# A change to a kernel

A Trainium2 kernel in Tile. Each change is traced through the code before it is run; then its result is given, and at the end why.

## The inputs

The reference program's inputs, by name, type and shape:

~~~text
x: float32 [32, 64, 256]
ctx_2048: float32 [32, 64, 256]
mask_BxS2_bk0: bool [32, 64]
L0_attn_Wq: float32 [256, 256]
L0_attn_bq: float32 [256]
L0_attn_Wk: float32 [256, 64]
L0_attn_bk: float32 [64]
L0_attn_Wv: float32 [256, 64]
L0_attn_bv: float32 [64]
L0_attn_Wo: float32 [256, 256]
L0_attn_bo: float32 [256]
L0_attn_alpha: float32 [16]
L0_xattn_gamma: float32 []
L0_ffn_Wr: float32 [8, 256]
L0_ffn_Wg: float32 [8, 176, 256]
L0_ffn_Wu: float32 [8, 176, 256]
L0_ffn_Wd: float32 [8, 256, 176]
L0_ffn_Wsg: float32 [352, 256]
L0_ffn_Wsu: float32 [352, 256]
L0_ffn_Wsd: float32 [256, 352]
L1_attn_W_in: float32 [1288, 256]
L1_attn_conv_w: float32 [768, 4]
L1_attn_conv_b: float32 [768]
L1_attn_dt_bias: float32 [8]
L1_attn_A_log: float32 [8]
L1_attn_D: float32 [8]
L1_attn_norm_weight: float32 [512]
L1_attn_W_out: float32 [256, 512]
L1_xattn_norm_w: float32 [256]
L1_xattn_wq: float32 [256, 256]
L1_xattn_wk: float32 [256, 256]
L1_xattn_wv: float32 [256, 256]
L1_xattn_wo: float32 [256, 256]
L1_xattn_wg: float32 [256, 256]
L1_ffn_gate_w: float32 [8, 256]
L1_ffn_w1: float32 [704, 256]
L1_ffn_w3: float32 [704, 256]
L1_ffn_w2: float32 [256, 704]
L1_ffn_a1: float32 [8, 16, 256]
L1_ffn_b1: float32 [8, 704, 16]
L1_ffn_a3: float32 [8, 16, 256]
L1_ffn_b3: float32 [8, 704, 16]
L1_ffn_a2: float32 [8, 16, 704]
L1_ffn_b2: float32 [8, 256, 16]
~~~

## The kernel

This version passes the check below. Parts that the changes do not touch are left out, as marked.

~~~python
import math
from contextlib import ExitStack, nullcontext
import numpy as np
import concourse.bass as bass
import concourse.tile as tile
from concourse import mybir
from concourse._compat import with_exitstack
F32 = mybir.dt.float32
F32R = mybir.dt.float32r
U8 = mybir.dt.uint8
I32 = mybir.dt.int32
AF = mybir.ActivationFunctionType
ALU = mybir.AluOpType
AX = mybir.AxisListType
PSUM = bass.MemoryType.PSUM
DRAM = bass.MemoryType.DRAM
MUL, ADD, SUB, MAX, MIN = ALU.mult, ALU.add, ALU.subtract, ALU.max, ALU.min
P = 128
B, S, D = 32, 64, 256
NT = B * S // P
NB = 4
TPB = NT // NB
BT = TPB * P
NEG = -1.0e30
LN_EPS = 1e-5
E0, F0, FS0 = 8, 176, 352
EF = E0 * F0
FT = EF + FS0
NSC = (FS0 + P - 1) // P
NS = (2 * NT * P + E0 * (P - 1)) // P
HF = F0 // 2
F1 = 704
NF1 = (F1 + P - 1) // P
_OFF, C_W = {}, 0
for _n, _w in (
    ("cos", 16), ("sin", 8), ("nsin", 8), ("caus", 64), ("hm", 8), ("gm", 4), ("ones2", 32),
    ("tri", 64), ("after", P), ("id", P), ("lt", 64), ("selA", P), ("selB", P),
    ("mA", 1), ("mB", 1), ("jm", 4), ("two", P), ("ahead", 64), ("selb", P),
):
    _OFF[_n] = (C_W, C_W + _w)
    C_W += _w
def _bc(ap, axis, n):
    ap = ap.unsqueeze(axis)
# ... lines 44 to 76 stand in the diff
R3 = 1, 5, 11, 12, 13, 14, 15
A3P = 2
NR5 = 2
D6 = 2
@with_exitstack
def decoder_kernel(ctx: ExitStack, tc: tile.TileContext, a, out):
    nc = tc.nc
    mm = nc.tensor.matmul
    tt = nc.vector.tensor_tensor
    gtt = nc.gpsimd.tensor_tensor
    const = ctx.enter_context(tc.tile_pool(name="const", bufs=1))
    res = ctx.enter_context(tc.tile_pool(name="res", bufs=1))
    sm = ctx.enter_context(tc.tile_pool(name="sm", bufs=3))
    dram = ctx.enter_context(tc.tile_pool(name="dram", bufs=1, space=DRAM))
    banks = {}
    def use_psum(phase, name, **bufs):
        banks.clear()
        for tag, n in bufs.items():
            banks[tag] = phase.enter_context(
                tc.tile_pool(name=f"{name}{tag}", bufs=n, space=PSUM)
            )
    def ps1(name, tag="s"):
        return banks[tag].tile([P, 512], F32, tag=tag, name=name)
    def ps2(name, tag="d"):
        return banks[tag].tile([P, 2, 512], F32, tag=tag, name=name)
    def split(hi, lo, src, hi_engine=nc.gpsimd, lo_engine=nc.gpsimd):
        if hi_engine is nc.scalar:
            nc.scalar.copy(hi, src)
        else:
            hi_engine.tensor_copy(hi, src)
        lo_engine.tensor_tensor(lo, src, hi, SUB)
    def fetch(parts, src, stage, lo_engine=nc.gpsimd, scale=None):
        shape = list(src.shape)
        s = stage[0:shape[0], 0:int(np.prod(shape[1:]))]
        if len(shape) == 3:
            s = s.rearrange("p (k n) -> p k n", k=shape[1])
        nc.sync.dma_start(out=s, in_=src)
        if scale is not None:
            scale(s)
        split(*parts, s, nc.scalar, lo_engine)
    def mm3(o, terms, start=True, stop=True, again=False):
        n = len(terms)
        for k, ((lh, ll), (rh, rl)) in enumerate(terms):
            for f, (x, y) in enumerate(((ll, rh), (lh, rl), (lh, rh))):
                mm(
# ... lines 122 to 130 left out
    def rsqrt_of(dst, src, eps, scale=1.0):
        nc.scalar.activation(dst, src, AF.Ln, bias=eps, scale=scale)
        nc.scalar.activation(dst, dst, AF.Exp, scale=-0.5)
# ... lines 134 to 136 left out
    K = {n: cst[:, lo:hi] for n, (lo, hi) in _OFF.items()}
    ident, hmask, tri = K["id"], K["hm"], K["tri"]
    def exact(pool, n):
        t = pool.tile([P, P], F32R, name=n + "r")
        nc.scalar.copy(t, K[n])
        return t
    def spread(name, w, pool):
        n = a[w].shape[0]
# ... lines 145 to 154 left out
    xTh = [res.tile([P, 2, BT], F32R, name=f"xTh{i}") for i in range(NB)]
    xTl = [res.tile([P, 2, BT], F32R, name=f"xTl{i}") for i in range(NB)]
    def xT_of(blk, k, s=slice(None)):
        return xTh[blk][:, k, s], xTl[blk][:, k, s]
    def halves(w, *idx):
        return w[0][idx], w[1][idx]
    def ln_stats(t, mv):
        st = sm.tile([P, 6], F32, name="ln_st")
        nc.vector.bn_stats(st, t)
        nc.vector.bn_aggr(mv, st)
    def ln_apply(i, t, mean, rstd):
        nc.vector.tensor_scalar(xt[i], t, mean, rstd, SUB, MUL)
    def transpose_x(i):
        blk, j = divmod(i, TPB)
# ... lines 169 to 176 left out
        tt(xTl[blk][:, :, j * P:(j + 1) * P], v, h, SUB)
    def layernorm(i, t, transposed=True, on_act=False):
        mv = sm.tile([P, 2], F32, name="ln_mv")
        ln_stats(t, mv)
        yield
        rs = sm.tile([P, 1], F32, name="ln_rs")
        rsqrt_of(rs, mv[:, 1:2], eps_ln)
        yield
        if on_act:
            nm = sm.tile([P, 1], F32, name="ln_nm")
# ... lines 187 to 191 left out
        if transposed:
            yield
            yield from transpose_x(i)
    def rsqrt_newton(dst, v, n):
        half = sm.tile([P, n], I32, name="rq_half")
        nc.vector.tensor_scalar(half, v.bitcast(I32), 1, None, ALU.arith_shift_right)
        nc.vector.tensor_scalar(dst.bitcast(I32), half, -1.0, float(0x5F3759DF), MUL, ADD)
        u = sm.tile([P, n], F32, name="rq_u")
        for _ in range(3):
            nc.vector.scalar_tensor_tensor(u, dst, -0.5, dst, MUL, MUL)
            tt(u, u, v, MUL)
            last = nc.vector.scalar_tensor_tensor(dst, u, 1.5, dst, ADD, MUL)
        return last
    def layernorm_block(blk, ts, transposed=True, order=None):
        mv = sm.tile([P, TPB, 2], F32, name="ln_mv4")
        with tc.issue_after(order.pop()) if order else nullcontext():
# ... lines 208 to 210 left out
        rs = sm.tile([P, TPB], F32, name="ln_rs4")
        v = sm.tile([P, TPB], F32, name="ln_v4")
        nc.vector.tensor_scalar(v, mv[:, :, 1], LN_EPS, None, ADD)
        last = rsqrt_newton(rs, v, TPB)
        if order is not None:
            order.append(last.ins)
        for j in range(TPB):
            ln_apply(blk * TPB + j, ts[j], mv[:, j, 0:1], rs[:, j:j + 1])
            yield
            if transposed:
                yield from transpose_x(blk * TPB + j)
    def ranks(pool, scratch, sc, n):
        gt, eq = scratch.rearrange("p (a n e j) -> a p n e j", a=2, e=8, j=8)
        of_j = _bc(sc, 2, 8)
        of_e = _bc(sc, 3, 8)
        tt(gt, of_j, of_e, ALU.is_gt)
        tt(eq, of_j, of_e, ALU.is_equal)
        tt(eq, eq, _bc(K["lt"].rearrange("p (e j) -> p e j", e=8), 1, n), MUL)
        tt(gt, gt, eq, ADD)
        rk = pool.tile([P, n, 8], F32, name="rk")
        nc.vector.tensor_reduce(rk, gt, AX.X, ADD)
        return rk
    def router_logits(pool, stage, blk, wr):
        pl = ps1("pl")
        mm3(pl[0:8, :], [(halves(wr, slice(None), k), xT_of(blk, k)) for k in range(2)])
        lt = stage()[0:8]
        nc.scalar.copy(lt, pl[0:8, :])
        yield
        pt = ps1("plt")
        for j in range(TPB):
            nc.tensor.transpose(pt[:, 8 * j:8 * j + 8], lt[:, j * P:(j + 1) * P], ident[0:8, 0:8])
        lg = pool.tile([P, TPB, 8], F32, name="lg")
        nc.vector.tensor_copy(lg, pt[:, 0:8 * TPB].rearrange("p (j e) -> p j e", e=8))
        yield
        return lg
# ... lines 246 to 252 stand in the diff
    w2p = layer0.enter_context(tc.tile_pool(name="w2p", bufs=1))
    cps, cms, xss = [], [], []
    def planes(pool):
        n = len(cps)
        cps.append((w1p if n < 2 else pool).tile([P, 4, 4, D], F32R, name=f"cp{n}", bufs=1))
        cms.append(pool.tile([P, 2, 4, 4, 32], F32, name=f"cm{n}", bufs=1))
        xss.append(pool.tile([P, 4, D], F32R, name=f"xs{n}", bufs=1))
    def init2(n):
        cp, cm, xs = cps[n], cms[n], xss[n]
        nc.gpsimd.memset(xs[96:128].bitcast(F32), 0.0)
        nc.gpsimd.memset(cm, 0.0)
        for j in range(4):
            c = (24 + j) % 27
            nc.gpsimd.memset(cm[:, :, :, j, c:c + 1], 1.0)
        yield
        for j in range(4):
            nc.gpsimd.memset(cp[0:96, :, j].bitcast(F32), 0.0)
            yield
        for j in range(4):
            nc.vector.tensor_copy(
                cp[96:128, :, j], _bc(_bc(K["jm"][96:128, j:j + 1], 1, 4), 3, D)[:, :, 0]
            )
            yield
    def copy2(n):
        nc.sync.dma_start(out=xss[n][96:128].bitcast(F32), in_=xss[0][96:128].bitcast(F32))
        nc.sync.dma_start(out=cms[n], in_=cms[0])
        nc.sync.dma_start(out=cps[n].bitcast(F32), in_=cps[0].bitcast(F32))
    dcs = [dram.tile([P, 8, 3, D], F32, name=f"dc{n}") for n in range(2)]
    def stack_context(pool, n, dq):
        parts = [pool.tile([P, D], F32R, name=f"c{k}", bufs=1) for k in "hl"]
        fetch(
            parts,
            a["ctx"][n * 1024:(n + 1) * 1024, :]
            .rearrange("(p d) q -> p d q", d=8)[:, dq, :],
            pool.tile([P, D], F32, name="cn", bufs=1),
        )
        for c, v in enumerate((parts[0], parts[0], parts[1])):
            nc.sync.dma_start(out=dcs[n][:, dq, c, :], in_=v.bitcast(F32))
    def rows2(i, pool):
        xh, xl = (pool.tile([P, D], F32R, name="x2" + k, tag="c" + k, bufs=1) for k in "hl")
        split(xh, xl, xt[i], nc.scalar)
        dx = dram.tile([P, 3, D], F32, name=f"dx{i}")
        nc.sync.dma_start(out=dx[:, 0:3:2, :], in_=_bc(xh.bitcast(F32), 1, 2))
        nc.sync.dma_start(out=dx[:, 1, :], in_=xl.bitcast(F32))
        nc.sync.dma_start(
            out=xss[i % NR][0:96].bitcast(F32), in_=dx.rearrange("(a r) c q -> (r c) a q", a=4)
        )
    def ctx2(i):
        cp, cm = cps[i % NR], cms[i % NR]
        n, t = divmod(i, 8)
        for j in range(4):
            nc.sync.dma_start(
                out=cp[24 * j:24 * j + 24, :, j].bitcast(F32),
                in_=dcs[n][16 * t:16 * t + 16]
                .rearrange("(a j) d c q -> j (d c) a q", j=4)[j],
            )
        cT = w2p.tile([P, 2, P], F32, name="cT")
        nc.sync.dma_start(
            out=cT,
            in_=a["ctxT"].rearrange("(k p) t -> p k t", p=P)[:, :, i * P:(i + 1) * P],
        )
        for j in range(4):
            nc.gpsimd.tensor_copy(
# ... lines 316 to 326 stand in the diff
            h = w0p.tile([P, 2, n], F32R, name=name + "h")
            lo = w0p.tile([P, 2, n], F32R, name=name + "l")
            for k in range(2):
                fetch((h[:, k], lo[:, k]), src[:, k, :], stage(), lo_engine)
            return h, lo
        def load_xT(blk, at, n, lo_engine):
            f = slice(at, at + n)
            parts = xTh[blk][:, :, f], xTl[blk][:, :, f]
            fetch(
                parts,
                a["xT"].rearrange("(k p) t -> p k t", p=P)[:, :, blk * BT + at:blk * BT + at + n],
                stage(), lo_engine,
# ... lines 339 to 343 left out
        bias = w0p.tile([P, 640], F32R, name="bias")
        nc.gpsimd.memset(bias.bitcast(F32), 0.0)
        for f in (slice(0, 384), slice(384, 640)):
            b0 = stage()[0:1, 0:f.stop - f.start]
            nc.sync.dma_start(out=b0, in_=a["L0_bias"][:, f])
            split(bias[0:1, f], bias[32:33, f], b0, nc.scalar, nc.vector)
        two, idr = exact(w0p, "two"), exact(w0p, "id")
        alpha = spread("alpha", "L0_alpha", w0p)
        load_xT(0, P, P, nc.vector)
        load_x(0)
        caus = w0p.tile([P, 8, S], F32R, name="caus")
        nc.gpsimd.tensor_copy(caus, _bc(K["caus"], 1, 8))
# ... lines 356 to 362 stand in the diff
            nc.gpsimd.memset(t, 0.0)
            vbd.append(t)
        def prepare():
            for i in range(2, TPB):
                load_x(i)
            yield
            for blk in range(1, NB):
                for at in range(0, BT, 2 * P):
                    load_xT(blk, at, 2 * P, nc.vector)
                for i in range(blk * TPB, (blk + 1) * TPB):
# ... lines 373 to 392 stand in the diff
            blk, j = divmod(i, TPB)
            s = slice(j * P, (j + 1) * P)
            pq = ps1("pq")
            mm(pq[:, 0:384], lhsT=two, rhs=bias[:, 0:384], start=True, stop=False)
            mm3(
                pq[:, 0:384], [(xT_of(blk, k, s), halves(wqkv, slice(None), k)) for k in range(2)],
                start=False,
            )
            yield
            vb = [vbd[(2 * i + b) % NV] for b in range(2)]
# ... lines 403 to 412 left out
            rn = sm.tile([P, 20], F32, name="rn")
            nc.vector.tensor_reduce(rn, sq, AX.X, ADD)
            nc.vector.tensor_scalar(rn, rn, 1e-18, None, MAX)
            yield
            nc.scalar.activation(rn, rn, AF.Ln)
            nc.scalar.activation(rn, rn, AF.Exp, scale=0.5)
            yield
            nc.vector.tensor_scalar(rn, rn, 1e-6, None, ADD)
            nc.vector.reciprocal(rn, rn)
            tt(rn[:, 0:16], rn[:, 0:16], alpha, MUL)
            qk = wk.tile([P, 20, 16], F32, name="qk")
            tt(qk, pq[:, 0:320].rearrange("p (h d) -> p h d", d=16), _bc(rn, 2, 16), MUL)
            yield
            ro = wk.tile([P, 20, 16], F32, name="ro")
            tt(ro, qk, _bc(K["cos"], 1, 20), MUL)
            cr = wk.tile([P, 20, 8, 2], F32, name="cr", tag="scr")
            pair = qk.rearrange("p h (d two) -> p h d two", two=2)
            gtt(cr[:, :, :, 0], pair[:, :, :, 1], _bc(K["nsin"], 1, 20), MUL)
            gtt(cr[:, :, :, 1], pair[:, :, :, 0], _bc(K["sin"], 1, 20), MUL)
            yield
            tt(ro, ro, cr.rearrange("p h d two -> p h (d two)"), ADD)
# ... lines 434 to 437 left out
            kv = _bc(ro[:, 16:20, :].rearrange("p g d -> p (g d)"), 1, 2)
# ... lines 439 to 441 left out
            gtt(kx[:, 1], kv, kx[:, 0], SUB)
            gtt(qx[:, :, 1], qv, qx[:, :, 0], SUB)
# ... lines 444 to 465 left out
            gtt(
                kbd.rearrange("p v b g s -> p (v b) g s"),
                _bc(kT.rearrange("p (v s) -> p v s", s=S), 2, 4),
                _bc(_bc(K["gm"], 1, 4), 3, S), MUL,
# ... lines 470 to 472 left out
            for b in range(2):
                psc = ps1("psc")
                mm(psc, lhsT=idr, rhs=caus.rearrange("p h s -> p (h s)"), start=True, stop=False)
                for p in range(2):
                    for v in range(2):
                        mm(
# ... lines 479 to 483 left out
                sc.append(psc.rearrange("p (h s) -> p h s", s=S))
            yield
            pr = wk.tile([P, 2, 8, S], F32, name="pr")
            mx = sm.tile([P, 2, 8], F32, name="mx")
            for b in range(2):
                nc.vector.tensor_reduce(mx[:, b], sc[b], AX.X, MAX)
                tt(pr[:, b], sc[b], _bc(mx[:, b], 2, S), SUB)
            yield
            nc.scalar.activation(pr, pr, AF.Exp)
            yield
            ppt = []
            for b in range(2):
                ppt.append(ps1("ppt"))
# ... lines 497 to 508 left out
            for b in range(2):
                for c in range(4):
                    mm(
# ... lines 512 to 514 left out
            for c in range(4):
                mm(
                    pav[32 * c:32 * c + 32, 256:512],
                    lhsT=K["ones2"], rhs=prT[:, :, c, :], start=True, stop=True,
# ... lines 519 to 522 left out
            nc.scalar.activation(R, R, AF.Exp, scale=-1.0)
# ... lines 524 to 534 left out
            nc.scalar.copy(yh, yf)
            yield
            gtt(yl, yf, yh, SUB)
            yield
            po = ps1("po")
            mm(po[:, 0:D], lhsT=two, rhs=bias[:, 384:640], start=True, stop=False)
            mm3(po[:, 0:D], [
                ((yh[:, n, :], yl[:, n, :]), halves(wo0, slice(None), n)) for n in range(2)
            ], start=False)
            yield
# ... lines 545 to 716 stand in the diff
            for g in range(4):
                for h in range(0, 4, 2):
                    for c in range(2):
                        pS = ps1("pS", "sS")
                        mm(
                            pS, lhsT=xs[0:96, g, c * P:(c + 1) * P],
                            rhs=cp[0:96, g, h:h + 2, :].rearrange("p h q -> p (h q)"),
                            start=True, stop=True,
                        )
                        nc.vector.tensor_reduce(
                            nm[:, c, g, h:h + 2], pS.rearrange("p (h l) -> p h l", h=2),
                            AX.X, MAX, negate=True,
                        )
                    yield
            nmx = wk2.tile([P, 2, 4, 4, 2], F32R, name="nmx")
# ... lines 732 to 738 left out
            ms = wk2.tile([32, D], F32, name="ms", bufs=1)
# ... lines 740 to 744 left out
            for _ in range(G2[1]):
                yield
            pw = ps1("pw", "sW")
            def weigh(es, j):
                for k in range(2):
                    for g in range(4):
                        mm(
# ... lines 752 to 755 left out
            before = None
            for j in range(4):
                es = []
                for g in range(4):
                    pT = ps1("pT", "sT")
                    for k in range(2):
                        mm(
# ... lines 763 to 766 left out
                    e = wk2.tile([P, 2, D], F32, name="e", bufs=NE)
                    nc.scalar.activation(e.rearrange("p k f -> p (k f)"), pT, AF.Exp, scale=isq)
                    es.append(e)
                    if g % 2:
                        yield
                if before is not None:
                    weigh(*before)
                before = (es, j)
            weigh(*before)
            done2.add(i)
            if i + NR < NT:
                ctx2(i + NR)
            ab = wk2.tile([P, 2, D], F32, name="ab")
# ... lines 780 to 782 left out
            for n in range(2):
                mm(pD[:, 0:D], lhsT=K[("selA", "selB")[n]], rhs=ab[:, n], start=n == 0, stop=n == 1)
            rd = wk2.tile([P, D], F32, name="rd", bufs=1)
            nc.scalar.activation(rd, pD[:, 0:D], AF.Ln)
            nc.scalar.activation(rd, rd, AF.Exp, scale=-1.0)
            u = wk2.tile([P, D], F32, name="u2", bufs=1)
            tt(u, pD[:, 0:D], rd, MUL)
            nc.vector.scalar_tensor_tensor(rd, u, 2.0, rd, SUB, MUL)
            o = wk2.tile([P, D], F32, name="o2")
            gtt(o, ab[:, 1], K["mB"].to_broadcast([P, D]), MUL)
            gtt(ab[:, 0], ab[:, 0], K["mA"].to_broadcast([P, D]), MUL)
            gtt(o, o, ab[:, 0], ADD)
            yield
            gtt(o, o, rd, MUL)
            if X2 == 0:
                yield
                nc.vector.scalar_tensor_tensor(xt[i], o, ngamma, xt[i], MUL, ADD)
            else:
                gtt(o, o, ngamma.to_broadcast([P, D]), MUL)
                gtt(xt[i], o, xt[i], ADD)
                yield
            for _ in layernorm(i, xt[i], on_act=X2 == 2):
                yield
# ... lines 806 to 820 stand in the diff
    with ExitStack() as phase:
        w3p = phase.enter_context(tc.tile_pool(name="w3p", bufs=1))
        wk = phase.enter_context(tc.tile_pool(name="p3", bufs=2))
        use_psum(phase, "p3", sA=3, sG=3, s=2)
        gu = [[
            cp.rearrange("p a j q -> p (a j q)")[:, 0:E0 * 2 * F0]
            .rearrange("p (e f) -> p e f", e=E0) for cp in cps[0:2]
        ], both(w3p, "gu1", E0, 2 * F0)]
        wd = [both(w3p, f"wd{c}", E0, D, rows=HF) for c in range(2)]
        def rest3():
            for k in range(2):
                for n, w in enumerate("gu"):
                    src = a[f"L0_{w}"][k * P:(k + 1) * P, 0:EF].rearrange("p (e f) -> p e f", e=E0)
                    for e in (slice(0, 4), slice(4, 8)):
                        fetch(
                            halves(gu[k], slice(None), e, slice(n * F0, (n + 1) * F0)),
                            src[:, e], stage3(),
                        )
                        yield
            src = a["L0_d"][0:EF].rearrange("(e c p) n -> p c e n", c=2, p=HF)
            for c in range(2):
                for e in range(0, E0, 2):
                    e = slice(e, e + 2)
                    fetch(halves(wd[c], slice(None), e), src[:, c, e], stage3(), nc.vector)
                    yield
        begun = set()
        def shared3(blk):
            acc = [ps1("acc3", "sA") for _ in range(2)]
            late = []
            def down(c, m, h):
                for n in range(2):
                    f = slice(n * P, (n + 1) * P)
                    mm3(
                        acc[n], [(halves(w3[c][1], slice(0, m), f), h)],
                        start=c == 0, stop=c == NSC - 1,
                    )
            for c in range(NSC):
                m = size3(c)
                pg = []
                for w in range(2):
                    pg.append(ps1("pg3", "sG"))
                    mm3(pg[w][0:m], [
                        (halves(w3[c][0], slice(None), w, k), xT_of(blk, k)) for k in range(2)
# ... lines 864 to 866 left out
                begun.add(blk)
                sg = wk.tile([P, BT], F32, name="sg")
                nc.scalar.activation(sg[0:m], pg[0][0:m], AF.Silu)
                h = wk.tile([P, BT], F32, name="h")
                tt(h[0:m], pg[1][0:m], sg[0:m], MUL)
                hx = [wk.tile([P, BT], F32R, name=f"h{n}") for n in "hl"]
# ... lines 873 to 876 left out
                late.append((c, m, (hx[0][0:m], hx[1][0:m])))
                if len(late) > 1:
                    down(*late.pop(0))
# ... lines 880 to 882 left out
            dT = [wk.tile([P, BT], F32, name="dT", tag="h") for _ in range(2)]
            for n in range(2):
                nc.scalar.copy(dT[n], acc[n])
            for j in range(TPB):
# ... lines 887 to 892 left out
                tt(t, pt[:, 0:D], t, ADD)
            yield
        words = []
        def slot3(t):
            g = wk.tile([P, D + 1], F32, name="g3", bufs=4)
            nc.gpsimd.indirect_dma_start(
                out=g, out_offset=None, in_=xd,
                in_offset=bass.IndirectOffsetOnAxis(ap=e3["tok"][:, t:t + 1], axis=0),
            )
            if not words:
                words.extend(
                    nc.tensor.value_load(e3["words"][0:1, n:n + 1], min_val=0, max_val=2 ** 24 - 1)
                    for n in range(5)
                )
            e = nc.tensor.compute_val(words[t // 8] // 8 ** (t % 8) % 8)
# ... lines 908 to 912 left out
            xs = [wk.tile([P, 2, P], F32R, name=f"xg{n}") for n in "hl"]
# ... lines 914 to 933 left out
            hs = [wk.tile([HF, 2, P], F32R, name=f"hs{n}") for n in "hl"]
# ... lines 935 to 948 left out
        for _ in rest3():
            pass
        def routing():
            n = 0
            for _ in router3(wk, lambda: wk.tile([P, BT], F32, name="sg"), NB - 1):
# ... lines 954 to 966 left out
        _interleave([slot3(t) for t in range(NS)], W3)
        _interleave([shared3(blk) for blk in range(H3, NB)], 2)
# ... lines 969 to 977 left out
    def load6(c, pool, stage):
# ... lines 979 to 984 left out
        for n in range(2):
            src = a["L1_w13"][n].rearrange("(k p) n -> p k n", p=P)[:, :, f]
            fetch(halves(w13, slice(None), slice(None), n), src, stage(), eng)
            yield
        for n in range(2):
# ... lines 990 to 992 left out
            at = slice(m * n % P, m * n % P + m)
# ... lines 994 to 996 left out
        for w, src in (a2, a["L1_a2"][f, :]), (w2, a["L1_w2"][f, :]):
# ... lines 998 to 1004 left out
    def start6():
        blocks4[-1].close()
        w6e = layer6.enter_context(tc.tile_pool(name="w6e", bufs=1, side="right"))
        def stage():
            return w6e.tile([P, D], F32, name="stg6e")
        wr6, a13 = both(w6e, "wr6", 2, 8), both(w6e, "a13", 2, 2, P)
        sel = w6e.tile([P, 5, P], F32R, name="sel6")
        rT = w6e.tile([P, BT], F32R, name="rT")
        rts = [w6e.tile([P, TPB, 32], F32R, name=f"rt6{n}") for n in range(2)]
        e6.update(wr=wr6, a13=a13, sel=sel, rT=rT, rts=rts)
# ... lines 1015 to 1018 left out
        for n in range(2):
            src = a["L1_a13"][n].rearrange("(k p) n -> p k n", p=P)
# ... lines 1021 to 1029 left out
    def router6(wk, stage, blk):
        lg = yield from router_logits(wk, stage, blk, e6["wr"])
        rt = e6["rts"][blk % 2]
        mx = sm.tile([P, TPB], F32, name="rt_mx")
        nc.vector.tensor_reduce(mx, lg, AX.X, MAX)
        ex = wk.tile([P, TPB, 8], F32, name="rt_ex")
# ... lines 1036 to 1038 left out
        rk = ranks(wk, stage(), lg, TPB)
        yield
        w = wk.tile([P, 2, TPB], F32, name="rt_w")
        for n in range(2):
            oh = rt[:, :, 8 * n:8 * n + 8]
            nc.vector.tensor_scalar(oh, rk, float(n), None, ALU.is_equal)
            g = wk.tile([P, TPB, 8], F32, name="rt_g")
            tt(g, ex, oh, MUL)
            nc.vector.tensor_reduce(w[:, n], g, AX.X, ADD)
        den = wk.tile([P, TPB], F32, name="rt_den")
# ... lines 1049 to 1053 left out
        for _ in range(4):
# ... lines 1055 to 1060 left out
    with ExitStack() as phase:
        w4p = phase.enter_context(tc.tile_pool(name="w4p", bufs=1))
        wk = phase.enter_context(tc.tile_pool(name="p4", bufs=2))
# ... lines 1064 to 1066 left out
            pool = blocks4[n].enter_context(tc.tile_pool(name=f"b4{n}", bufs=1, side="right"))
# ... lines 1068 to 1070 left out
        def load_split4(pool, name, src, k, n, scale=None):
            h = pool.tile([P, k, n], F32R, name=name + "h")
            lo = pool.tile([P, k, n], F32R, name=name + "l")
# ... lines 1074 to 1093 left out
        after, idr = exact(w4p, "after"), exact(w4p, "id")
# ... lines 1095 to 1098 left out
        dax = [w4p.tile([P, NT, 8], F32R, name=f"da{n}") for n in "hl"]
        stage_of, used4, done4 = [0] * NB, set(), set()
        def stage():
            return wk.tile([P, BT], F32, name="scr", bufs=1)
# ... lines 1103 to 1170 left out
        def tile4(i):
# ... lines 1172 to 1174 left out
            ra = [wk.tile([P, 8, S], F32R, name=f"ra{n}", tag="cv", bufs=4) for n in "hl"]
# ... lines 1176 to 1192 left out
            pc = ps1("pc")
            mm(pc, lhsT=idr, rhs=ahead.rearrange("p h l -> p (h l)"), start=True, stop=False)
            for n in range(2):
                mm(
                    pc, lhsT=after, rhs=ra[n].rearrange("p h l -> p (h l)"),
# ... lines 1198 to 1246 left out
            yT = [wk.tile([P, 4, P], F32R, name=f"yT{n}") for n in "hl"]
# ... lines 1248 to 1327 left out
        def tile5(i):
# ... lines 1329 to 1374 left out
            mx = sm.tile([P, 2, 8], F32, name="mx")
# ... lines 1376 to 1420 left out
            yx = [wk.tile([P, 4, P], F32R, name=f"y5{n}", tag=f"yT{n}")[:, 0:2] for n in "hl"]
# ... lines 1422 to 1467 left out
        programs = [tile4(i) for i in range(NT)]
# ... lines 1469 to 1471 left out
        for blk in range(NB):
# ... lines 1473 to 1486 left out
    with ExitStack() as phase:
        w6p = phase.enter_context(tc.tile_pool(name="w6p", bufs=1))
        wk = phase.enter_context(tc.tile_pool(name="p6", bufs=2))
        use_psum(phase, "p6", d=2, sA=2, s=2)
        def stage():
            return wk.tile([P, D], F32, name="stg6")
# ... lines 1493 to 1506 left out
                got[name] = [wk.tile([P, 2, BT], F32R, name=name + n) for n in "hl"]
# ... lines 1508 to 1564 left out
                    x = [wk.tile([P, BT], F32R, name=f"g6{k}{n}") for k in "hl"]
# ... lines 1566 to 1632 left out
            lx = [wk.tile([P, BT], F32R, name=f"g6{k}0") for k in "hl"]
# ... lines 1634 to 1677 left out
        for n, _ in enumerate(prologue6(0, gots[0])):
# ... lines 1679 to 1691 left out
        before = None
        for blk in range(NB):
            main = block6(blk, gots[blk])
            programs = [main]
            if blk == 0:
                programs = [loads, main, *last]
# ... lines 1698 to 1700 left out
def _consts():
    c = np.zeros((P, C_W), np.float32)
    def put(name, v):
        lo, hi = _OFF[name]
# ... lines 1705 to 1734 left out
def _places():
    p = np.arange(P)
    own = [np.tile(p, (P, 1)), p[:, None] < p[None, :], P * np.arange(2 * NT)[None, :] + p[:, None]]
    own.append(np.tile(8 ** np.arange(8), (P, 1)))
# ... lines 1739 to 1799 left out
~~~

## The check

Each version is built for the chip and then run in the instruction-level simulator with its race detector on. The run must end, and the outputs must be finite and agree with the reference within bounds. A version can fail by a data race, a semaphore race, a deadlock, NaN or inf, wrong values, a read of memory that it has not written, or a refusal by the build. The simulator fills memory that was never written with NaN and refuses most reads of bytes that still belong to an earlier tile. Tile gives a tile its slot at its first write; tiles of one tag take their slots in the order in which the code first writes them, while other ready work may be reordered; a deadlock over slots is found when the kernel is built. The race detector takes semaphore waits and drains, with what follows from them, as order. Queue order serves between TensorE's matmuls and transposes, except in the row-tile case below; on another engine it does not order a compute instruction's write after an earlier compute instruction's read, whatever the distance. It also counts as data races, when nothing orders them, two engines on one PSUM bank and 32-partition quadrant, reads included; two matmuls from different row tiles of one tiling mode into one bank and quadrant; and two Pool instructions in which different Q7 cores both read or both write the same 16 partitions, the cores being counted from each operand's start partition. A wait on an engine's compute instruction covers its earlier compute instructions. Most reads of SBUF or PSUM bytes last written under another tensor's name are refused, padding included.

## Change 1, to the kernel above

~~~diff
--- before.py
+++ after.py
@@ -44,33 +44,40 @@
     shape = list(ap.shape)
     shape[axis] = n
     return ap.to_broadcast(shape)
-def _interleave(programs, width, lag=1, aside=()):
-    waiting, running, since, aside = list(programs), [], lag, list(aside)
-    beside = []
-    while waiting or running or aside or beside:
-        if waiting and len(running) < width and (since >= lag or not running):
-            ready, g = waiting[0] if isinstance(waiting[0], tuple) else (None, waiting[0])
-            if ready is None or ready():
-                waiting.pop(0)
-                running.append(g)
-                since = 0
+def _interleave(programs, width, lag=1, aside=(), other=((), 0, 1)):
+    lists = [
+        [list(p), [], w, la, la] for p, w, la in ((programs, width, lag), other)
+    ]
+    aside, beside = list(aside), []
+    while aside or beside or any(x[0] or x[1] for x in lists):
+        for x in lists:
+            waiting, running, w, la, since = x
+            if waiting and len(running) < w and (since >= la or not running):
+                ready, g = waiting[0] if isinstance(waiting[0], tuple) else (None, waiting[0])
+                if ready is None or ready():
+                    waiting.pop(0)
+                    running.append(g)
+                    x[4] = 0
         for x in list(aside):
             if x[0]():
                 aside.remove(x)
                 beside.append(x[1])
-        assert running or beside
-        for some in running, beside:
+        assert beside or any(x[1] for x in lists)
+        for some in [x[1] for x in lists] + [beside]:
             for g in list(some):
                 if next(g, "end") == "end":
                     some.remove(g)
-        since += 1
+        for x in lists:
+            x[4] += 1
 UPTO = 6
-B1, W1, L1 = 2, 6, 2
+B1, W1, L1 = 1, 4, 4
+K1 = 4
+NV = 8
 L4, L5, W5 = 2, 2, 11
 I5 = 9
 A3 = 2
-N2 = 4
-NE = 8
+N2 = 3
+NE = 6
 X2 = 0
 W2, L2, G2 = 5, 8, (4, 4)
 H3, W3, S3 = 2, 7, (1,)
@@ -246,7 +253,7 @@
     def dump():
         for i in range(NT):
             nc.sync.dma_start(out=out[i * P:(i + 1) * P, :], in_=xt[i])
-    N1, NR = 3, N2
+    NR = N2
     under = ctx.enter_context(ExitStack())
     layer0 = ctx.enter_context(ExitStack())
     w1p = under.enter_context(tc.tile_pool(name="w1p", bufs=1))
@@ -316,11 +323,156 @@
                 cm[:, :, :, j, 8 * j:8 * j + 8],
                 cT.rearrange("p k (a j d) -> p k a j d", a=4, j=4)[:, :, :, j],
             )
+    EARLY3 = 3
+    w3, e3 = {}, {}
+    layer3 = ctx.enter_context(ExitStack())
+    xd = dram.tile([2 * NT * P, D + 1], F32, name="xd")
+    by_choice = xd.rearrange("(n i p) d -> p n i d", n=2, p=P)
+    yd = dram.tile([NS * P, D], F32, name="yd")
+    def size3(c):
+        return min(P, FS0 - c * P)
+    def both(pool, name, *shape, rows=P):
+        return [pool.tile([rows, *shape], F32R, name=name + n) for n in "hl"]
+    def load3(c, pool, stage):
+        m = size3(c)
+        f = slice(EF + c * P, EF + c * P + m)
+        gu, wd = both(pool, f"gu{c}", 2, 2, m), both(pool, f"wd{c}", D)
+        w3[c] = gu, wd
+        for n, w in enumerate(("L0_g", "L0_u")):
+            src = a[w].rearrange("(k p) n -> p k n", p=P)[:, :, f]
+            fetch(halves(gu, slice(None), n), src, stage(), nc.vector)
+            yield
+        fetch(halves(wd, slice(0, m)), a["L0_d"][f, :], stage())
+        yield
+    def start3():
+        w3e = layer3.enter_context(tc.tile_pool(name="w3e", bufs=1, side="right"))
+        e3["pool"] = w3e
+        wr = both(w3e, "wr3", 2, 8)
+        oh = w3e.tile([P, 2, NT, 8], F32, name="oh3")
+        wt = w3e.tile([P, 2, NT], F32, name="wt3")
+        sel = w3e.tile([P, NT + 1, 8], F32R, name="sel3")
+        e3.update(wr=wr, oh=oh, wt=wt, sel=sel)
+        nc.gpsimd.memset(sel[:, NT].bitcast(F32), 0.0)
+        places = w3e.tile([P, 2 * P + 2 * NT + 8], F32, name="places")
+        nc.sync.dma_start(out=places, in_=a["places"])
+        for n, lo, hi in (
+            ("iota", 0, P), ("before", P, 2 * P), ("tid", 2 * P, 2 * P + 2 * NT),
+            ("octal", 2 * P + 2 * NT, 2 * P + 2 * NT + 8),
+        ):
+            K[n] = places[:, lo:hi]
+        fetch(wr, a["L0_r"].rearrange("(k p) n -> p k n", p=P), scratch3())
+        yield
+        for c in range(EARLY3):
+            yield from load3(c, w3e, scratch3)
+    def scratch3():
+        return stage3()[:, 0:BT]
+    def stage3():
+        return e3["pool"].tile([P, 4 * F0], F32, name="stg3", bufs=2)
+    def router3(wk, scratch, blk):
+        lg = yield from router_logits(wk, scratch, blk, e3["wr"])
+        mx = wk.tile([P, TPB], F32, name="rt_mx")
+        nc.vector.tensor_reduce(mx, lg, AX.X, MAX)
+        ex = wk.tile([P, TPB, 8], F32, name="rt_ex")
+        tt(ex, lg, _bc(mx, 2, 8), SUB)
+        yield
+        nc.scalar.activation(ex, ex, AF.Exp)
+        yield
+        den = wk.tile([P, TPB], F32, name="rt_den")
+        nc.vector.tensor_reduce(den, ex, AX.X, ADD)
+        nc.vector.reciprocal(den, den)
+        tt(ex, ex, _bc(den, 2, 8), MUL)
+        rk = ranks(wk, scratch(), ex, TPB)
+        i = slice(blk * TPB, (blk + 1) * TPB)
+        nc.vector.tensor_scalar(e3["sel"][:, i], rk, 1.5, None, ALU.is_lt)
+        for n in range(2):
+            oh = e3["oh"][:, n, i]
+            nc.vector.tensor_scalar(oh, rk, float(n), None, ALU.is_equal)
+            g = wk.tile([P, TPB, 8], F32, name="rt_g")
+            tt(g, ex, oh, MUL)
+            nc.vector.tensor_reduce(e3["wt"][:, n, i], g, AX.X, ADD)
+            nc.sync.dma_start(out=by_choice[:, n, i, D], in_=e3["wt"][:, n, i])
+        yield
+    def route3(pool, wk):
+        before = exact(pool, "before")
+        ones = pool.tile([P, P], F32R, name="ones3")
+        nc.gpsimd.memset(ones.bitcast(F32), 1.0)
+        oh, sel = e3["oh"], e3["sel"]
+        pc = ps1("pc3", "sA")[:, 0:(NT + 1) * 8]
+        mm(pc, lhsT=before, rhs=sel.rearrange("p i e -> p (i e)"), start=True, stop=False)
+        for i in range(NT):
+            mm(
+                pc[:, (i + 1) * 8:].rearrange("p (i e) -> p i e", e=8), lhsT=ones,
+                rhs=_bc(sel[:, i], 1, NT - i), start=False, stop=i == NT - 1,
+            )
+        yield
+        n8 = wk.tile([P, 8], I32, name="n8")
+        nc.vector.tensor_scalar(n8, pc[:, NT * 8:], float(P - 1), None, ADD)
+        nc.vector.tensor_scalar(n8, n8, 7, None, ALU.arith_shift_right)
+        nf = wk.tile([P, 8], F32, name="nf")
+        nc.vector.tensor_copy(nf, n8)
+        m8 = wk.tile([P, 8, 8], F32, name="m8", bufs=1)
+        tt(m8, K["lt"].rearrange("p (e j) -> p e j", e=8), _bc(nf, 1, 8), MUL)
+        off = wk.tile([P, 8], F32, name="off")
+        nc.vector.tensor_reduce(off, m8, AX.X, ADD)
+        at = wk.tile([P, NT, 8], F32, name="at")
+        nc.vector.scalar_tensor_tensor(
+            at, _bc(off, 1, NT), float(P), pc[:, 0:NT * 8].rearrange("p (i e) -> p i e", e=8),
+            MUL, ADD,
+        )
+        tmp = wk.tile([P, 2, NT, 8], F32, name="tmp3", bufs=1)
+        tt(tmp, oh, _bc(at, 1, 2), MUL)
+        at2 = wk.tile([P, 2 * NT], F32, name="at2")
+        nc.vector.tensor_reduce(at2.rearrange("p (n i) -> p n i", n=2), tmp, AX.X, ADD)
+        ati = sm.tile([P, 2 * NT], I32, name="ati", bufs=1)
+        nc.vector.tensor_copy(ati, at2)
+        part = []
+        for n, (op, c) in enumerate(((ALU.arith_shift_right, 7), (ALU.bitwise_and, P - 1))):
+            v = wk.tile([P, 2 * NT], I32, name=f"pi{n}")
+            nc.vector.tensor_scalar(v, ati, c, None, op)
+            part.append(wk.tile([P, 2 * NT], F32, name=f"pf{n}"))
+            nc.vector.tensor_copy(part[n], v)
+        slot, row = part
+        yield
+        pi = ps1("pi3", "sA")[:, 0:40]
+        for n in range(0, 2 * NT, 2):
+            if n % 6 == 0:
+                m = min(6, 2 * NT - n)
+                ta = wk.tile([P, D + 1], F32R, name="ta3", tag="g3", bufs=4)
+                ta = ta[:, 0:40 * m].rearrange("p (m t) -> p m t", t=40)
+                tt(ta, _bc(K["iota"][:, 0:40], 1, m), _bc(slot[:, n:n + m], 2, 40), ALU.is_equal)
+                tt(ta, ta, _bc(K["tid"][:, n:n + m], 2, 40), MUL)
+            ra = wk.tile([P, 2, P], F32R, name="ra3", tag="xg" + "hl"[n // 2 % 2])
+            for m in range(2):
+                (nc.gpsimd if n % 8 == A3P else nc.vector).tensor_scalar(
+                    ra[:, m], K["iota"], row[:, n + m:n + m + 1], None, ALU.is_equal
+                )
+                mm(pi, lhsT=ra[:, m], rhs=ta[:, (n + m) % 6], start=n + m == 0, stop=n + m == 2 * NT - 1)
+            if n % 8 == 6:
+                yield
+        tok = pool.tile([P, 40], I32, name="tok3")
+        nc.vector.tensor_copy(tok, pi)
+        tt(off, off, nf, ADD)
+        le = wk.tile([P, 40, 8], F32, name="le", bufs=1)
+        tt(le, _bc(off, 1, 40), _bc(K["iota"][:, 0:40], 2, 8), ALU.is_le)
+        ex = wk.tile([P, 40], F32, name="ex3")
+        nc.vector.tensor_reduce(ex, le, AX.X, ADD)
+        ev = ex.rearrange("p (w j) -> p w j", j=8)
+        nc.vector.tensor_scalar(ex, ex, float(E0 - 1), None, MIN)
+        tt(ev, ev, _bc(K["octal"], 1, 5), MUL)
+        wf = wk.tile([P, 5], F32, name="wf3")
+        nc.vector.tensor_reduce(wf, ev, AX.X, ADD)
+        words = pool.tile([P, 5], I32, name="words")
+        nc.vector.tensor_copy(words, wf)
+        e3.update(at=ati, tok=tok, words=words)
+        yield
     with ExitStack() as phase:
-        w0p = phase.enter_context(tc.tile_pool(name="w0p", bufs=1))
-        use_psum(phase, "p1", s=3)
-        wk = phase.enter_context(tc.tile_pool(name="p1", bufs=B1))
-        st = phase.enter_context(tc.tile_pool(name="st1", bufs=2))
+        use_psum(phase, "p2", sT=2, sS=2, sW=1, s=3)
+        wk2 = phase.enter_context(tc.tile_pool(name="p2", bufs=2))
+        phase1 = phase.enter_context(ExitStack())
+        done1, begun2 = set(), set()
+        w0p = phase1.enter_context(tc.tile_pool(name="w0p", bufs=1))
+        wk = phase1.enter_context(tc.tile_pool(name="p1", bufs=B1))
+        st = phase1.enter_context(tc.tile_pool(name="st1", bufs=2))
         def stage():
             return st.tile([P, 512], F32, name="stg")
         def load_split(name, src, n, lo_engine):
@@ -356,7 +508,6 @@
         load_xT(0, 2 * P, 2 * P, nc.vector)
         load_x(1)
         wo0 = load_split("wo0", a["L0_o"].rearrange("k p n -> p k n"), 256, nc.gpsimd)
-        NV = 16
         vbd = []
         for n in range(NV):
             t = w0p.tile([P, 2, 32], F32, name=f"vbd{n}")
@@ -373,20 +524,20 @@
                     load_x(i)
                 for _ in range(4):
                     yield
-            for _ in range(N1):
+            for _ in range(NR):
                 planes(w2p)
             for _ in init2(0):
                 yield
                 yield
-            for n in range(1, N1):
+            for n in range(1, NR):
                 copy2(n)
                 yield
                 yield
             for dq in range(8):
-                stack_context(st, 0, dq)
-                yield
-                yield
-            for i in range(N1):
+                stack_context(wk2, 0, dq)
+                yield
+                yield
+            for i in range(NR):
                 ctx2(i)
                 yield
         def tile1(i):
@@ -545,172 +696,20 @@
             t = wk.tile([P, D], F32, name="t")
             tt(t, po[:, 0:D], xt[i], ADD)
             yield from layernorm(i, t, transposed=False)
-            if i < N1:
-                rows2(i, st)
-        _interleave([tile1(0), prepare()] + [tile1(i) for i in range(1, NT)], W1 + 1, L1)
-    if UPTO == 1:
-        return dump()
-    EARLY3 = 3
-    w3, e3 = {}, {}
-    layer3 = ctx.enter_context(ExitStack())
-    xd = dram.tile([2 * NT * P, D + 1], F32, name="xd")
-    by_choice = xd.rearrange("(n i p) d -> p n i d", n=2, p=P)
-    yd = dram.tile([NS * P, D], F32, name="yd")
-    def size3(c):
-        return min(P, FS0 - c * P)
-    def both(pool, name, *shape, rows=P):
-        return [pool.tile([rows, *shape], F32R, name=name + n) for n in "hl"]
-    def load3(c, pool, stage):
-        m = size3(c)
-        f = slice(EF + c * P, EF + c * P + m)
-        gu, wd = both(pool, f"gu{c}", 2, 2, m), both(pool, f"wd{c}", D)
-        w3[c] = gu, wd
-        for n, w in enumerate(("L0_g", "L0_u")):
-            src = a[w].rearrange("(k p) n -> p k n", p=P)[:, :, f]
-            fetch(halves(gu, slice(None), n), src, stage(), nc.vector)
-            yield
-        fetch(halves(wd, slice(0, m)), a["L0_d"][f, :], stage())
-        yield
-    def start3():
-        w3e = layer3.enter_context(tc.tile_pool(name="w3e", bufs=1, side="right"))
-        e3["pool"] = w3e
-        wr = both(w3e, "wr3", 2, 8)
-        oh = w3e.tile([P, 2, NT, 8], F32, name="oh3")
-        wt = w3e.tile([P, 2, NT], F32, name="wt3")
-        sel = w3e.tile([P, NT + 1, 8], F32R, name="sel3")
-        e3.update(wr=wr, oh=oh, wt=wt, sel=sel)
-        nc.gpsimd.memset(sel[:, NT].bitcast(F32), 0.0)
-        places = w3e.tile([P, 2 * P + 2 * NT + 8], F32, name="places")
-        nc.sync.dma_start(out=places, in_=a["places"])
-        for n, lo, hi in (
-            ("iota", 0, P), ("before", P, 2 * P), ("tid", 2 * P, 2 * P + 2 * NT),
-            ("octal", 2 * P + 2 * NT, 2 * P + 2 * NT + 8),
-        ):
-            K[n] = places[:, lo:hi]
-        fetch(wr, a["L0_r"].rearrange("(k p) n -> p k n", p=P), scratch3())
-        yield
-        for c in range(EARLY3):
-            yield from load3(c, w3e, scratch3)
-    def scratch3():
-        return stage3()[:, 0:BT]
-    def stage3():
-        return e3["pool"].tile([P, 4 * F0], F32, name="stg3", bufs=2)
-    def router3(wk, scratch, blk):
-        lg = yield from router_logits(wk, scratch, blk, e3["wr"])
-        mx = wk.tile([P, TPB], F32, name="rt_mx")
-        nc.vector.tensor_reduce(mx, lg, AX.X, MAX)
-        ex = wk.tile([P, TPB, 8], F32, name="rt_ex")
-        tt(ex, lg, _bc(mx, 2, 8), SUB)
-        yield
-        nc.scalar.activation(ex, ex, AF.Exp)
-        yield
-        den = wk.tile([P, TPB], F32, name="rt_den")
-        nc.vector.tensor_reduce(den, ex, AX.X, ADD)
-        nc.vector.reciprocal(den, den)
-        tt(ex, ex, _bc(den, 2, 8), MUL)
-        rk = ranks(wk, scratch(), ex, TPB)
-        i = slice(blk * TPB, (blk + 1) * TPB)
-        nc.vector.tensor_scalar(e3["sel"][:, i], rk, 1.5, None, ALU.is_lt)
-        for n in range(2):
-            oh = e3["oh"][:, n, i]
-            nc.vector.tensor_scalar(oh, rk, float(n), None, ALU.is_equal)
-            g = wk.tile([P, TPB, 8], F32, name="rt_g")
-            tt(g, ex, oh, MUL)
-            nc.vector.tensor_reduce(e3["wt"][:, n, i], g, AX.X, ADD)
-            nc.sync.dma_start(out=by_choice[:, n, i, D], in_=e3["wt"][:, n, i])
-        yield
-    def route3(pool, wk):
-        before = exact(pool, "before")
-        ones = pool.tile([P, P], F32R, name="ones3")
-        nc.gpsimd.memset(ones.bitcast(F32), 1.0)
-        oh, sel = e3["oh"], e3["sel"]
-        pc = ps1("pc3", "sA")[:, 0:(NT + 1) * 8]
-        mm(pc, lhsT=before, rhs=sel.rearrange("p i e -> p (i e)"), start=True, stop=False)
-        for i in range(NT):
-            mm(
-                pc[:, (i + 1) * 8:].rearrange("p (i e) -> p i e", e=8), lhsT=ones,
-                rhs=_bc(sel[:, i], 1, NT - i), start=False, stop=i == NT - 1,
-            )
-        yield
-        n8 = wk.tile([P, 8], I32, name="n8")
-        nc.vector.tensor_scalar(n8, pc[:, NT * 8:], float(P - 1), None, ADD)
-        nc.vector.tensor_scalar(n8, n8, 7, None, ALU.arith_shift_right)
-        nf = wk.tile([P, 8], F32, name="nf")
-        nc.vector.tensor_copy(nf, n8)
-        m8 = wk.tile([P, 8, 8], F32, name="m8", bufs=1)
-        tt(m8, K["lt"].rearrange("p (e j) -> p e j", e=8), _bc(nf, 1, 8), MUL)
-        off = wk.tile([P, 8], F32, name="off")
-        nc.vector.tensor_reduce(off, m8, AX.X, ADD)
-        at = wk.tile([P, NT, 8], F32, name="at")
-        nc.vector.scalar_tensor_tensor(
-            at, _bc(off, 1, NT), float(P), pc[:, 0:NT * 8].rearrange("p (i e) -> p i e", e=8),
-            MUL, ADD,
-        )
-        tmp = wk.tile([P, 2, NT, 8], F32, name="tmp3", bufs=1)
-        tt(tmp, oh, _bc(at, 1, 2), MUL)
-        at2 = wk.tile([P, 2 * NT], F32, name="at2")
-        nc.vector.tensor_reduce(at2.rearrange("p (n i) -> p n i", n=2), tmp, AX.X, ADD)
-        ati = sm.tile([P, 2 * NT], I32, name="ati", bufs=1)
-        nc.vector.tensor_copy(ati, at2)
-        part = []
-        for n, (op, c) in enumerate(((ALU.arith_shift_right, 7), (ALU.bitwise_and, P - 1))):
-            v = wk.tile([P, 2 * NT], I32, name=f"pi{n}")
-            nc.vector.tensor_scalar(v, ati, c, None, op)
-            part.append(wk.tile([P, 2 * NT], F32, name=f"pf{n}"))
-            nc.vector.tensor_copy(part[n], v)
-        slot, row = part
-        yield
-        pi = ps1("pi3", "sA")[:, 0:40]
-        for n in range(0, 2 * NT, 2):
-            if n % 6 == 0:
-                m = min(6, 2 * NT - n)
-                ta = wk.tile([P, D + 1], F32R, name="ta3", tag="g3", bufs=4)
-                ta = ta[:, 0:40 * m].rearrange("p (m t) -> p m t", t=40)
-                tt(ta, _bc(K["iota"][:, 0:40], 1, m), _bc(slot[:, n:n + m], 2, 40), ALU.is_equal)
-                tt(ta, ta, _bc(K["tid"][:, n:n + m], 2, 40), MUL)
-            ra = wk.tile([P, 2, P], F32R, name="ra3", tag="xg" + "hl"[n // 2 % 2])
-            for m in range(2):
-                (nc.gpsimd if n % 8 == A3P else nc.vector).tensor_scalar(
-                    ra[:, m], K["iota"], row[:, n + m:n + m + 1], None, ALU.is_equal
-                )
-                mm(pi, lhsT=ra[:, m], rhs=ta[:, (n + m) % 6], start=n + m == 0, stop=n + m == 2 * NT - 1)
-            if n % 8 == 6:
-                yield
-        tok = pool.tile([P, 40], I32, name="tok3")
-        nc.vector.tensor_copy(tok, pi)
-        tt(off, off, nf, ADD)
-        le = wk.tile([P, 40, 8], F32, name="le", bufs=1)
-        tt(le, _bc(off, 1, 40), _bc(K["iota"][:, 0:40], 2, 8), ALU.is_le)
-        ex = wk.tile([P, 40], F32, name="ex3")
-        nc.vector.tensor_reduce(ex, le, AX.X, ADD)
-        ev = ex.rearrange("p (w j) -> p w j", j=8)
-        nc.vector.tensor_scalar(ex, ex, float(E0 - 1), None, MIN)
-        tt(ev, ev, _bc(K["octal"], 1, 5), MUL)
-        wf = wk.tile([P, 5], F32, name="wf3")
-        nc.vector.tensor_reduce(wf, ev, AX.X, ADD)
-        words = pool.tile([P, 5], I32, name="words")
-        nc.vector.tensor_copy(words, wf)
-        e3.update(at=ati, tok=tok, words=words)
-        yield
-    with ExitStack() as phase:
-        use_psum(phase, "p2", sT=2, sS=3, sW=1, s=2)
-        wk2 = phase.enter_context(tc.tile_pool(name="p2", bufs=2))
+            done1.add(i)
+        def close1():
+            phase1.close()
+            yield
         isq = 1.0 / math.sqrt(8.0)
         done2, ln2 = set(), set()
-        def more2():
-            for i in range(N1, NR):
-                planes(wk2)
-                yield from init2(i)
-                ctx2(i)
-                yield
         def tile2(i):
             assert i < NR or i - NR in done2
             cp, cm, xs = cps[i % NR], cms[i % NR], xss[i % NR]
-            if i >= N1:
-                rows2(i, wk2)
+            rows2(i, wk2)
             if i < 4:
                 for dq in (2 * i, 2 * i + 1):
                     stack_context(wk2, 1, dq)
+            begun2.add(i)
             for _ in range(G2[0]):
                 yield
             nm = wk2.tile([P, 2, 4, 4], F32, name="nm")
@@ -806,15 +805,23 @@
             for n in range(2):
                 nc.sync.dma_start(out=by_choice[:, n, i, 0:D], in_=xt[i])
             ln2.add(i)
-        _interleave([tile2(i) for i in range(NT)], W2, L2, [
-            (lambda: True, more2()),
-            (lambda: len(ln2) >= A3, start3())
-        ] + [
-            (
-                lambda n=(blk + 1) * TPB: ln2 >= set(range(n)),
-                router3(wk2, scratch3, blk),
-            ) for blk in range(NB - 1)
-        ])
+        def ready1(i):
+            return lambda: i < K1 or i - K1 in begun2
+        def ready2(i):
+            return lambda: i in done1 and (i < NR or i - NR in done2)
+        _interleave(
+            [tile1(0), prepare()] + [(ready1(i), tile1(i)) for i in range(1, NT)], W1 + 1, L1,
+            [(lambda: len(done1) == NT, close1())]
+            + [(lambda: len(done1) == NT and len(ln2) >= A3, start3())]
+            + [
+                (
+                    lambda n=(blk + 1) * TPB: "wr" in e3 and ln2 >= set(range(n)),
+                    router3(wk2, scratch3, blk),
+                ) for blk in range(NB - 1)
+            ], ([(ready2(i), tile2(i)) for i in range(NT)], W2, L2),
+        )
+    if UPTO == 1:
+        return dump()
     if UPTO <= 2:
         return dump()
     layer0.close()
~~~

### Trace

**Step 1. Hunks in order.**
- `_interleave` steps two lists plus `beside` each round. `W1` goes 6→4, `L1` 2→4, `NV` 16→8, `N2` 4→3, `NE` 8→6, `B1` 2→1, and `K1` is 4.
- `N1` goes and `NR` is 3. This touches `cps`, `cms`, `xss`.
- The phase-3 helpers move up. One PSUM set serves both phases: sT=2, sS=2, sW=1, s=3. `wk2` opens first, then `w0p`, `p1`, `st1` under `phase1`.
- `prepare` builds `NR` plane sets, and `stack_context` now takes `wk2`.
- `tile1` ends with `done1.add(i)`. `close1` is new. `rows2` always runs in `tile2`, and `begun2` is new.
- One `_interleave` call runs both phases, with `ready1` and `ready2`.

**Step 2. PSUM.** 2+2+1+3 is 8 tiles of `[P, 512]` F32, each one 2 KiB bank. The Trainium skill's PSUM page gives 8 banks per partition, so the set fits exactly.

**Step 3. Pool lifetime.** Could `close1` free pools still in use?
- It needs `len(done1) == NT`, and `done1.add(i)` is the last statement of `tile1`.
- The pools close in the order st1, p1, w0p, the reverse of opening. `wk2` was opened before them.
- `start3` may enter `beside` in the same round, but it stands behind `close1` in that list.
- `prepare` uses `stage()` only in its early segments.

Nothing fails here. An SBUF total cannot be formed with so many tiles left out.

**Step 4. Progress of the lists.** Can the gates lock?
- `ready1(4)` needs 0 in `begun2`.
- `tile2(0)` needs only 0 in `done1`, and `begun2.add(i)` comes before its first yield.
- The assertion needs one running program. When tiles 0 to 3 are done, `tile2(0)` can start.

No trace-time lock appears. For `vbd`, NV=8 gives two per tile and so four tiles. Reuse by tile 4 is an ordinary tracked dependency.

**Step 5. Who orders `prepare` before `tile2`?** The old call finished all of `prepare` before any `tile2` was traced. Now the gate is
`return lambda: i in done1 and (i < NR or i - NR in done2)`.
Nothing in it names `prepare`. The question is whether the round count saves it.

Rounds of `prepare`:
- `tile1(0)` starts in round 0. With `L1 = 4`, `prepare` starts in round 4.
- It has one yield, then 3·4 = 12 yields over blocks 1 to 3. `planes` and the first `init2(0)` segment fall in round 17.
- `init2` has 9 yields, each followed by two yields of `prepare`. The `cp[0:96]` memsets fall in rounds 19, 21, 23, 25, and the `jm` rows in 27, 29, 31, 33.
- The generator ends in round 35, which also runs `copy2(1)`. `copy2(2)` is in 37.
- `stack_context(wk2, 0, dq)` runs in 39, 41, …, 53.
- `ctx2(0)`, `ctx2(1)` and `ctx2(2)` run in 55, 56 and 57.

**Step 6. Rounds of `tile1(0)` and `tile2(0)`.** Let Y be the number of yields in `tile1`.
- Printed yields are: after `pq`, after the MAX on `rn`, after the Exp of `rn`, after `qk`, after `cr`, after `sc`, after the SUB into `pr`, after its Exp, after `yh`, after `yl`, after `po`, and two in `layernorm`. That is 13.
- Some lines are left out, so Y is not exact. The old version called `rows2(0)` at the end of `tile1(0)` and indexed `xss[0]`, made in old round 2+13 = 15, so Y is at least 16.
- The left-out parts are about 75 lines, mostly arithmetic. A Y in the twenties is plausible.

`tile2(0)` starts in round Y+1. `for _ in range(G2[0])` gives four yields, so the first
`rhs=cp[0:96, g, h:h + 2, :]` is traced in round Y+5. For `ctx2(0)` to come first, Y must reach 50, or 37 yields beyond the printed ones. That is very unlikely.

**Step 7. Contents of the bytes read.** With Y near 24, the score matmuls of `tile2(0)` start in round 29.
- `cps[0][0:96]` holds the zero memsets, complete by round 25. The DMA from `dcs[0]` in `ctx2(0)` comes in 55. Tile tracks dependencies in traced order, so the later DMA is made to wait for these reads instead of feeding them.
- `cms[0]` holds zeros and the 1.0 columns. The `cT` copies into `8 * j:8 * j + 8` also come in round 55.
- The `pT` matmuls begin after 8 yields of scores and `G2[1]` = 4 more, near Y+17 = 41. They last 8 yields, to about 49. All of these also precede 55.

Tile 0 therefore attends to an all-zero context. Its scores are uniform and its weighted sum lacks the values, yet everything is finite.

**Step 8. Tiles 1 and 3.**
- `tile2(1)` starts at Y+9 with `L2` = 8 and reads `cps[1]` from Y+13 = 37. `copy2(1)` in 35 has given it the zeros, and `ctx2(1)` in 56 is too late for the scores. With Y below 22 the read would precede `copy2(1)` and meet unwritten memory.
- `tile2(0)` then runs `ctx2(i + NR)`, that is `ctx2(3)`, near round 49 to 52. It fills `cps[0]` with tile 3's context. `prepare` calls `ctx2(0)` in round 55 and overwrites this with tile 0's context, so tile 3 is wrong as well.

**Step 9. Can NaN come first?** `ctx2(3)` reads all eight `d` of `dcs[0][48:64]`. `stack_context` for dq=7 is traced in round 53. If `ctx2(3)` is traced before that, its DMA reads DRAM not yet written. `ctx2(0)` later rewrites the same `cp` rows, probably before `tile2(3)` reads them in about Y+30. Whether this shows depends on left-out yields, while step 7 holds for every plausible Y.

**Step 10. Remaining places.**
- `rows2(0)` finds its planes: `tile2(0)` starts in round 17 or later, and the first list is stepped before the second.
- Router asides require `"wr" in e3`, so `e3["wr"]` exists first.
- `NE` = 6 against four `e` tiles per `j`: `weigh(*before)` for the previous `j` comes only after four new ones, so 8 are live. Could this lock? The fifth `e` of the next group takes a slot only after release. The third tile of group j=1 is the seventh, and it needs the first released by `weigh` of j=0, traced after the eighth Exp. TensorE may reorder ready work when scheduled. The `weigh` matmuls of j=0 need nothing from the seventh `e`, so the scheduler can place them earlier. This lock is not established.

**Step 11. Weighing.** The surest fault is the missing gate on `prepare`: tiles 0 and 1 read zeroed context planes, and tile 3 gets the wrong context. The forecast is finite wrong values. An unwritten read of `dcs[0]` or `cps[1]` is the nearest alternative, and a slot lock from `NE` comes behind it.

Verdict before the run: it gives wrong values (chance of passing: 7 in 100).

### Result

The version produced NaN or inf.

~~~text
NonfiniteError: dc0_106 has 6144 nan elements, 25%
~~~

## Trying a fix

Step 9, through step 5's missing gate: `ctx2(3)` reads 4·8·3·256 = 24576 elements of `dc0` per `j`; 6144, the 25%, are the two unwritten `dq`, 6 and 7. Tiles below `NR` must wait for their own `ctx2`, which follows every `stack_context` of `prepare`.

~~~diff
--- before.py
+++ after.py
@@ -470,5 +470,5 @@
         wk2 = phase.enter_context(tc.tile_pool(name="p2", bufs=2))
         phase1 = phase.enter_context(ExitStack())
-        done1, begun2 = set(), set()
+        done1, begun2, filled = set(), set(), set()
         w0p = phase1.enter_context(tc.tile_pool(name="w0p", bufs=1))
         wk = phase1.enter_context(tc.tile_pool(name="p1", bufs=B1))
@@ -540,4 +540,5 @@
             for i in range(NR):
                 ctx2(i)
+                filled.add(i)
                 yield
         def tile1(i):
@@ -809,5 +810,5 @@
             return lambda: i < K1 or i - K1 in begun2
         def ready2(i):
-            return lambda: i in done1 and (i < NR or i - NR in done2)
+            return lambda: i in done1 and (i in filled if i < NR else i - NR in done2)
         _interleave(
             [tile1(0), prepare()] + [(ready1(i), tile1(i)) for i in range(1, NT)], W1 + 1, L1,
~~~

`tile2(0)` now starts in round 56, after `ctx2(0)`, so all of `dcs[0]` is written before `ctx2(3)`, and `prepare` no longer overwrites tile 3's planes. `prepare` needs no `tile2`, so the gates cannot lock. No tile is added. The build already accepted the space and `NE`. The remaining risk is a slot lock in the new order, or a race or wrong bytes after `close1` that the NaN hid. Chance of passing: 77 in 100.

The patched version passed the check.

The run confirms the gate: with the added set, `tile2(0)` to `tile2(2)` each wait for their own `ctx2`. It was not run on a chip. The patch cures the fault and keeps the merged call, `NE`, `NV` and the bank set. It gives up most of the overlap of these tiles with `prepare`, and through `ready1` it holds `tile1(4)` back as well. The forecast's round 56 rests on left-out yields: Y must not exceed 55.

## Why change 1 failed

The simulator fills memory never written with NaN, and Tile orders a read only after writes traced before it. Before the change, the whole phase-1 `_interleave`, `prepare` included, was traced before any `tile2`; that boundary ordered the planes of tiles 0 to 2, and all of `dcs[0]`, before their readers, with no gate.

In the failing version a chip would read in `ctx2(3)` whatever the DRAM held before, and attend to zeroed planes (not run).

The trace in hindsight. Step 9 found the failing read but set it aside: "`ctx2(0)` later rewrites the same `cp` rows, probably before `tile2(3)` reads them". It assumed that only the consumer of `cp` matters, whereas the read of the DRAM source already fails, so a later rewrite of `cp` saves nothing. The quoted order is not safe either: with Y = 24 the first read in Y+30 is round 54, one round before `ctx2(0)` in 55.

The trace's own numbers decide it. By the printed yields `ctx2(3)` falls in Y+25, and plane 7 in round 53, with `prepare` stepped first in a round, so every Y up to 27 gives the unwritten read. Step 6 had put Y at 16 or more, and step 7 took it near 24. Step 11 therefore ranked wrongly.

Steps 5 to 8 stand as a second harm from the same missing gate: tiles 0 and 1 would read zeroed context. Step 8 missed tile 2, whose scores begin near round 45 against `ctx2(2)` in 57. The patched version has none of these, by the same gate.

Step 10 left the `NE` lock open. The failing version was built and ran as far as the NaN report, and the patched version passes with `NE = 6`, so no such lock exists in either. Its "fifth `e` of the next group" is a slip: a group has four, and the trace then rightly names the third.

To carry over. When two phases are merged into one interleaved call, list every preparing generator that the old phase boundary finished and find what now puts its writes before their readers in the traced order, be it a gate or a count of rounds. Check the first read of each buffer that it fills, in DRAM as well as on chip, because an unwritten source fails even if its destination is rewritten later.
